# A change to a kernel

A Trainium2 kernel in Tile. Each change is traced through the code before it is run; then its result is given, and at the end why.

## The inputs

From the reference program:

~~~python
kernel_name = 'mk_decoder_preln_d2_seqx_r8_a07fb5'
~~~

The reference program's inputs, by name, type and shape:

~~~text
x: float32 [1, 1024, 128]
ctx_768: float32 [1, 6404, 96]
L0_attn_w_q: float32 [128, 128]
L0_attn_w_k: float32 [128, 128]
L0_attn_w_v: float32 [128, 128]
L0_attn_w_o: float32 [128, 128]
L0_xattn_wq: float32 [128, 128]
L0_xattn_bq: float32 [128]
L0_xattn_wk: float32 [96, 128]
L0_xattn_bk: float32 [128]
L0_xattn_wv: float32 [96, 128]
L0_xattn_bv: float32 [128]
L0_xattn_wo: float32 [128, 128]
L0_xattn_bo: float32 [128]
L0_ffn_rw1: float32 [128, 512]
L0_ffn_rb1: float32 [512]
L0_ffn_rw2: float32 [512, 8]
L0_ffn_rb2: float32 [8]
L0_ffn_W1: float32 [8, 128, 512]
L0_ffn_b1: float32 [8, 512]
L0_ffn_W2: float32 [8, 512, 128]
L0_ffn_b2: float32 [8, 128]
L1_attn_Wq: float32 [128, 128]
L1_attn_bq: float32 [128]
L1_attn_Wdown: float32 [128, 32]
L1_attn_bdown: float32 [32]
L1_attn_Wup: float32 [32, 256]
L1_attn_bup: float32 [256]
L1_attn_Wout: float32 [128, 128]
L1_attn_bout: float32 [128]
L1_xattn_w_q: float32 [128, 1024]
L1_xattn_w_kv: float32 [96, 2048]
L1_xattn_w_out: float32 [1024, 128]
L1_xattn_b_out: float32 [128]
L1_ffn_Wg: float32 [128, 8]
L1_ffn_bg: float32 [8]
L1_ffn_W1: float32 [8, 128, 512]
L1_ffn_W2: float32 [8, 512, 128]
L1_ffn_W3: float32 [8, 128, 512]
~~~

## The kernel

This version passes the check below. Parts that the changes do not touch are left out, as marked.

~~~python
from collections import deque
from contextlib import ExitStack
import numpy as np
import concourse.bass as bass
import concourse.tile as tile
from concourse import mybir
from concourse.masks import make_identity
FP = mybir.dt.float32
FPR = mybir.dt.float32r
BF = mybir.dt.bfloat16
I32 = mybir.dt.int32
AF = mybir.ActivationFunctionType
ALU = mybir.AluOpType
AX = mybir.AxisListType
PSUM = bass.MemoryType.PSUM
DRAM = bass.MemoryType.DRAM
T = 1024
TH = 512
E = 128
H = 16
HP = 8
DH = 8
SK = 6404
NKT = 51
CTX = 96
NE = 8
FF = 512
NC = FF // 128
EPS = 1e-5
D_LO = 1e-26
D_HI = 1e30
VW = 168
NFLAG = 32
ISQ8 = float(1.0 / np.sqrt(np.float32(8.0)))
NEG = -3.0e38
def ktile(j, s):
    return min(128, s - 128 * j)
class Task:
    def __init__(self, gen):
        self.gen, self.done = gen, False
    def step(self):
        if not self.done:
            try:
                next(self.gen)
            except StopIteration:
                self.done = True
    def finish(self):
        while not self.done:
            self.step()
class Decoder:
    def __init__(self, tc, io, out, exact_max, flags=None):
        self.tc, self.nc, self.io, self.out = tc, tc.nc, io, out
        self.exact = exact_max
        self.flags = flags
        self.nflag = 0
        self.pre = "g_" if exact_max else "f_"
        self.tasks = deque()
    def pool(self, ctx, name, bufs=1, **kw):
        if "space" not in kw:
            kw["reuse_waits"] = "tile"
        return ctx.enter_context(self.tc.tile_pool(name=self.pre + name, bufs=bufs, **kw))
    def mm(self, out, lhsT, rhs, start=True, stop=True, **kw):
        self.nc.tensor.matmul(out=out, lhsT=lhsT, rhs=rhs, start=start, stop=stop, **kw)
    def sc(self, name="sc"):
        return self.ps.tile([128, 2, 512], FP, name=name, tag="sc")
    def bank(self, name="acc"):
        return self.pa.tile([128, 512], FP, name=name, tag="acc")
    def wk(self, i, name, dtype=FP):
        return self.wkp.tile([128, TH], dtype, name=name, tag=f"s{i}")
    def spawn(self, gen):
        t = Task(gen)
        self.tasks.append(t)
        return t
    def tick(self, n=1):
        for _ in range(n):
            while self.tasks and self.tasks[0].done:
                self.tasks.popleft()
            if self.tasks:
                self.tasks[0].step()
    def need(self, *tasks):
        for t in tasks:
            t.finish()
    def run(self):
        with ExitStack() as ctx:
            self.setup(ctx)
            with ExitStack() as cr:
                with ExitStack() as cb:
                    self.open_l0(cb)
                    with ExitStack() as cq:
                        self.open_a0(cq)
                        pre = [Task(self.a0_pre(h)) for h in range(2)]
                        kv0 = [Task(self.k0_steps()), Task(self.v0_steps())]
                        pre[0].step()
                        self.init_l0()
                        self.need(pre[0])
                        self.load_ops(self.a0, 0, TH, 0)
                        self.need(pre[1])
                        self.load_ops(self.a0, 0, TH, 4)
                        self.tasks.extend(kv0)
                        self.attend8(0, TH, True, self.a0, tick=1, lag=2,
                                     ahead=lambda: self.load_ops(self.a0, 1, T, 0))
                        self.need(kv0[0])
                        pre = Task(self.chain(self.tail8(0, self.a0), self.x0_pre(0)))
# ... lines 104 to 135 left out
    def chain(self, *gens):
        for g in gens:
            yield from g
    def pause(self, n):
        for _ in range(n):
            yield
    def store(self, h):
        self.nc.sync.dma_start(
            out=self.out.rearrange("o (t p) d -> p (o t) d", p=128)[:, 4 * h:4 * h + 4, :], in_=self.x[h])
    def setup(self, ctx):
# ... lines 146 to 150 left out
        self.wkp = self.pool(ctx, "wk", bufs=1)
# ... lines 152 to 154 left out
        self.xT = [None, None]
        self.xn = [None, None]
        xin = self.io["x"].rearrange("o (t p) d -> p (o t) d", p=128)
        for h in range(2):
            self.x[h] = self.xp.tile([128, 4, E], FP, name="x", tag=f"x{h}")
            (nc.sync if h == 0 else nc.scalar).dma_start(out=self.x[h], in_=xin[:, 4 * h:4 * h + 4, :])
        self.ident = c.tile([128, 128], FP, name="ident")
        make_identity(nc, self.ident)
        self.ones = c.tile([128, 128], FP, name="ones")
        nc.vector.memset(self.ones, 1.0)
        self.onesb = c.tile([128, 128], BF, name="onesb")
        nc.vector.memset(self.onesb, 1.0)
        self.mhalf = c.tile([128, 4], FP, name="mhalf")
        nc.vector.memset(self.mhalf, -0.5)
        self.half = c.tile([128, 1], FP, name="half")
        nc.vector.memset(self.half, 0.5)
        bf = c.tile([128, H, DH], FP, name="blkf")
# ... lines 172 to 176 left out
        self.blk = c.tile([128, 128], BF, name="blk")
        nc.vector.tensor_copy(self.blk, bf.rearrange("p h d -> p (h d)"))
        self.half2 = c.tile([128, 32], BF, name="half2")
# ... lines 180 to 182 left out
    def new_flag(self):
        f = self.flags[:, self.nflag:self.nflag + 1]
        self.nflag += 1
        return f
    def bcast_row(self, pool, ap, n, name):
        t = pool.tile([128, n], FP, name=name)
        self.nc.sync.dma_start(out=t, in_=ap.rearrange("(o d) -> o d", o=1).broadcast_to([128, n]))
        return t
    def load(self, pool, name, shape, eng=None):
        t = pool.tile(shape, FP, name=name)
        (eng or self.nc.sync).dma_start(out=t, in_=self.io[name])
        return t
    def norm_steps(self, h):
        nc = self.nc
        x = self.x[h]
        st = self.lnp.tile([128, 4, 6], FP, name="ln_st", tag=f"st{h}")
        mv = self.lnp.tile([128, 4, 2], FP, name="ln_mv", tag=f"mv{h}")
        ve = self.lnp.tile([128, 4], FP, name="ln_ve", tag=f"ve{h}")
        rs = self.lnp.tile([128, 4], FP, name="ln_rs", tag=f"rs{h}")
        xn = self.lnp.tile([128, 4, E], FP, name="ln_xn", tag=f"xn{h}")
        xT = self.lnp.tile([128, TH], FP, name="ln_xT", tag=f"xT{h}")
        for t in range(4):
            nc.vector.bn_stats(out=st[:, t, :], in_=x[:, t, :])
        for t in range(4):
            nc.vector.bn_aggr(out=mv[:, t, :], in_=st[:, t, :])
        nc.gpsimd.tensor_scalar(ve, mv[:, :, 1], EPS, None, ALU.add)
        nc.gpsimd.tensor_tensor(rs, ve, self.mhalf, ALU.pow)
        yield
        for t in range(4):
            nc.vector.tensor_scalar(xn[:, t, :], x[:, t, :], mv[:, t, 0:1], rs[:, t:t + 1],
                                    ALU.subtract, ALU.mult)
        yield
        tp = self.sc("tp")
        for t in range(4):
            nc.tensor.transpose(tp[:, 0, 128 * t:128 * t + 128], xn[:, t, :], self.ident)
        nc.vector.tensor_copy(xT, tp[:, 0, :])
        self.xn[h], self.xT[h] = xn, xT
        yield
    def split3(self, dst, src, tmp):
        nc = self.nc
        nc.vector.tensor_copy(dst[:, 0, :], src)
        nc.vector.tensor_tensor(tmp, src, dst[:, 0, :], ALU.subtract)
        nc.vector.tensor_copy(dst[:, 1, :], tmp)
        nc.vector.tensor_tensor(dst[:, 2, :], tmp, dst[:, 1, :], ALU.subtract)
    def write_q(self, aug, q4):
        dma = self.nc.sync.dma_start
        dma(out=aug[:, 0:3, :], in_=q4[:, 0:3, :])
        dma(out=aug[:, 3:5, :], in_=q4[:, 0:2, :])
        dma(out=aug[:, 5:7, :], in_=q4[:, 0:4:3, :])
    def write_k(self, aug, k4, eng=None):
        dma = (eng or self.nc.sync).dma_start
        n = k4.shape[-1]
        dma(out=aug[:, 0:3, :], in_=k4[:, 0:1, :].broadcast_to([128, 3, n]))
        dma(out=aug[:, 3:5, :], in_=k4[:, 1:2, :].broadcast_to([128, 2, n]))
        dma(out=aug[:, 5:7, :], in_=k4[:, 2:4, :])
    def head_norms(self, src, n, dst):
        sq = self.wkp.tile([128, TH], BF, name="sq", tag="sq")
        self.nc.gpsimd.tensor_tensor(sq[:, 0:n], src, src, ALU.mult)
        t = self.sc("nm")
        self.mm(t[:, 0, 0:n], self.blk, sq[:, 0:n])
        self.nc.vector.tensor_reduce(dst, t[:, 0, 0:n], AX.X, ALU.max)
        return t[:, 0, 0:n]
    def shift_row(self, q2, qmx, kmx, dst):
        nc = self.nc
        s = [self.wkp.tile([128, 1], FP, name=f"sh{i}") for i in range(5)]
        nc.vector.tensor_scalar(s[0], qmx, 1e-30, None, ALU.max)
        nc.vector.tensor_tensor(s[1], kmx, s[0], ALU.mult)
        nc.vector.reciprocal(s[2], s[0])
        nc.vector.tensor_tensor(s[2], kmx, s[2], ALU.mult)
        nc.gpsimd.tensor_tensor(s[3], s[1], self.half, ALU.pow)
        nc.gpsimd.tensor_tensor(s[4], s[2], self.half, ALU.pow)
        nc.vector.tensor_scalar(s[3], s[3], -0.0625, None, ALU.mult)
        nc.vector.tensor_scalar(s[4], s[4], -0.0625, None, ALU.mult)
        nc.vector.tensor_scalar(dst, q2, s[4], s[3], ALU.mult, ALU.add)
    def q_steps(self, L, h, qT, kmx):
        nc = self.nc
        q4 = self.wkp.tile([128, 4, TH], BF, name="q4", tag="q4")
        tmp = self.wk(6, "tmp")
        self.split3(q4, qT, tmp)
        yield
        if self.exact:
            nc.vector.memset(q4[:, 3, :], 0.0)
        else:
            mq = self.wkp.tile([128, 1], FP, name="mq", tag="mq")
            q2 = self.head_norms(qT, TH, mq)
            yield
            self.shift_row(q2, mq, kmx, q4[:, 3, :])
        self.write_q(L["qa"][h], q4)
        yield
    def open_l0(self, ctx):
        nc, io = self.nc, self.io
        sp = self.pool(ctx, "l0")
        kp = self.pool(ctx, "l0_k")
        t2 = self.pool(ctx, "l0_t2", bufs=2)
        dp = self.pool(ctx, "l0_d", space=DRAM)
        self.ctxT = kp.tile([CTX + 1, SK], FP, name="ctxT")
        n = 4
        w = SK // n
        for i in range(n):
            (nc.gpsimd if i % 2 else nc.sync).dma_start(out=self.ctxT[:, i * w:(i + 1) * w],
                                                        in_=io["ctxT"][:, i * w:(i + 1) * w])
        Kt = [kp.tile([128, SK], BF, name=f"kt{i}") for i in range(2)]
        Qt = [kp.tile([128, 2, TH], BF, name=f"qt{i}") for i in range(2)]
        c = dict(t2=t2, K=Kt, sp=sp, loads=0)
        self.a0 = dict(c, name="a0", ops={}, batch=4)
        self.x0 = dict(c, name="x0", ops={}, batch=1, Q=Qt)
        for L, s in ((self.a0, T), (self.x0, SK)):
            L["ka"] = dp.tile([128, 7, s], BF, name=L["name"] + "_ka")
            L["qa"] = [dp.tile([128, 7, TH], BF, name=f"{L['name']}_qa{h}") for h in range(2)]
            L["od"] = [dp.tile([HP, 4, 32, TH], FP, name=f"{L['name']}_od{h}") for h in range(2)]
        if self.exact:
            self.gp = self.pool(ctx, "l0_g")
            self.gd = self.pool(ctx, "l0_gd", bufs=2, space=DRAM)
        w = self.load(sp, "a0_w", [128, 4, E], nc.scalar)
        self.kvw = self.load(sp, "x0_wkv", [CTX + 1, 2, E], nc.scalar)
        self.a0["w"], self.a0["wo"] = w, w[:, 3, :]
        self.a0["bo"] = None
        x0w = self.load(sp, "x0_w", [128, 2, E])
        self.x0["wq"], self.x0["wo"] = x0w[:, 0, :], x0w[:, 1, :]
        self.x0["bq"] = self.load(sp, "x0_bq", [128, 1])
        self.x0["bo"] = self.bcast_row(sp, io["x0_bo"], E, "x0_bo")
        self.a0["mx"] = [sp.tile([128, 2], FP, name=f"a0_mx{h}") for h in range(2)]
        self.x0["kmax"] = sp.tile([128, 16], FP, name="x0_kmax")
        self.a0["V"] = [sp.tile([128, 4, VW], FP, name=f"va{h}") for h in range(2)]
        self.V0 = sp.tile([128, NKT, VW], FP, name="V0")
    def open_a0(self, ctx):
        qp = self.pool(ctx, "a0_q")
        self.a0["Q"] = [qp.tile([128, 4, 2, TH], BF, name=f"qb{i}") for i in range(2)]
    def init_l0(self):
        nc = self.nc
        for i in range(2):
            nc.vector.memset(self.a0["Q"][i], 0.0)
            for b in (32, 96):
                nc.gpsimd.memset(self.a0["K"][i][b:b + 32, :], 0.0)
        for h in range(2):
            nc.gpsimd.memset(self.a0["V"][h], 1.0)
        for i in range(2):
            nc.gpsimd.memset(self.x0["Q"][i], 0.0)
        nc.gpsimd.memset(self.V0, 1.0)
    def v_view(self, V):
        return V[:, :, 0:144].rearrange("p t (h n) -> p t h n", n=9)[:, :, :, 0:8]
    def a0_pre(self, h):
        nc, L = self.nc, self.a0
        yield from self.norm_steps(h)
        xT, w = self.xT[h], L["w"]
        pj = self.sc("pj")
        for i in (1, 0):
            self.mm(pj[:, i, :], w[:, i, :], xT)
        c4 = L["t2"].tile([128, 2, 4, TH], BF, name="k4", tag="k4")
        r = L["t2"].tile([128, 2, TH], FP, name="kr", tag="kr", bufs=1)
        nc.scalar.copy(c4[:, :, 0, :], pj)
        nc.vector.tensor_tensor(r, pj, c4[:, :, 0, :], ALU.subtract)
        if not self.exact:
            sq = L["t2"].tile([128, 2, TH], BF, name="ksq", tag="ksq", bufs=1)
            nc.scalar.activation(sq, pj, AF.Square)
        yield
        nc.gpsimd.memset(c4[:, 1, 3, :], 1.0)
        nc.vector.tensor_copy(c4[:, :, 1, :], r)
        nc.vector.tensor_tensor(c4[:, :, 2, :], r, c4[:, :, 1, :], ALU.subtract)
        self.write_k(L["ka"][:, :, TH * h:TH * h + TH], c4[:, 1], nc.gpsimd)
        yield
        if self.exact:
            nc.vector.memset(c4[:, 0, 3, :], 0.0)
        else:
            nm = self.sc("nm")
            for i in (1, 0):
                self.mm(nm[:, i, :], self.blk, sq[:, i, :])
            mx = L["mx"][h]
            nc.vector.tensor_reduce(mx, nm, AX.X, ALU.max)
            if h:
                nc.vector.tensor_tensor(mx[:, 1:2], L["mx"][0][:, 1:2], mx[:, 1:2], ALU.max)
            self.shift_row(nm[:, 0, :], mx[:, 0:1], mx[:, 1:2], c4[:, 0, 3, :])
        self.write_q(L["qa"][h], c4[:, 0])
        yield
        pv = self.sc("pv")
        for t in range(4):
            self.mm(pv[:, 0, 128 * t:128 * t + 128], xT[:, 128 * t:128 * t + 128], w[:, 2, :])
        nc.scalar.copy(self.v_view(L["V"][h]), pv[:, 0, :].rearrange("p (t h d) -> p t h d", t=4, d=DH))
        yield
    def k0_steps(self):
        nc, L = self.nc, self.x0
        w = self.kvw
        nch = (SK + T - 1) // T
        for c in range(nch):
            n = min(T, SK - T * c)
            sl = slice(T * c, T * c + n)
            pj = self.sc("pk").rearrange("p a b -> p (a b)")
            for q in range(0, n, 512):
                e = min(n, q + 512)
                self.mm(pj[:, q:e], w[:, 0, :], self.ctxT[:, T * c + q:T * c + e])
            k4 = L["t2"].tile([128, 4, T], BF, name="k4", tag="k4")
            r = L["t2"].tile([128, T], FP, name="kr", tag="kr", bufs=1)
            nc.scalar.copy(k4[:, 0, 0:n], pj[:, 0:n])
            nc.gpsimd.memset(k4[:, 3, 0:n], 1.0)
            yield
            nc.vector.tensor_tensor(r[:, 0:n], pj[:, 0:n], k4[:, 0, 0:n], ALU.subtract)
            if not self.exact:
                sq = L["t2"].tile([128, T], BF, name="ksq", tag="ksq", bufs=1)
                nc.gpsimd.tensor_tensor(sq[:, 0:n], k4[:, 0, 0:n], k4[:, 0, 0:n], ALU.mult)
            yield
            nc.vector.tensor_copy(k4[:, 1, 0:n], r[:, 0:n])
            nc.vector.tensor_tensor(k4[:, 2, 0:n], r[:, 0:n], k4[:, 1, 0:n], ALU.subtract)
            self.write_k(L["ka"][:, :, sl], k4[:, :, 0:n])
            yield
            if not self.exact:
                t = self.sc("nm").rearrange("p a b -> p (a b)")
                for q in range(0, n, 512):
                    e = min(n, q + 512)
                    self.mm(t[:, q:e], self.blk, sq[:, q:e])
                nc.vector.tensor_reduce(L["kmax"][:, c:c + 1], t[:, 0:n], AX.X, ALU.max)
        if not self.exact:
            km = L["sp"].tile([128, 1], FP, name="x0_km")
            nc.vector.tensor_reduce(km, L["kmax"][:, 0:nch], AX.X, ALU.max)
            L["km"] = km
    def v0_steps(self):
        nc, w = self.nc, self.kvw
        vv = self.v_view(self.V0)
        for j0 in range(0, NKT, 4):
            pv = self.sc("pv")
            js = range(j0, min(j0 + 4, NKT))
            for j in js:
                kw = ktile(j, SK)
                self.mm(pv[0:kw, 0, 128 * (j - j0):128 * (j - j0) + 128], self.ctxT[:, 128 * j:128 * j + kw],
                        w[:, 1, :])
            full = sum(ktile(j, SK) == 128 for j in js)
            pr = pv[:, 0, :].rearrange("p (t h d) -> p t h d", t=4, d=DH)
            eng = nc.vector.tensor_copy if (j0 // 4) % 2 else nc.scalar.copy
            if full:
                eng(vv[:, j0:j0 + full], pr[:, 0:full])
            if full < len(js):
                kw = ktile(js[-1], SK)
                eng(vv[0:kw, js[-1]], pr[0:kw, full])
            yield
    def x0_pre(self, h):
        nc, L = self.nc, self.x0
        yield from self.norm_steps(h)
        pj = self.sc("pj")
        self.mm(pj[:, 0, :], L["wq"], self.xT[h])
        qT = self.wk(4, "qT")
        nc.vector.tensor_scalar(qT, pj[:, 0, :], L["bq"], None, ALU.add)
        yield
        yield from self.q_steps(L, h, qT, L.get("km"))
    def load_ops(self, L, h, s, p):
        if (h, p) in L["ops"]:
            return L["ops"][(h, p)]
        dma = self.nc.sync.dma_start
        kr = L["ka"].rearrange("p g n -> (p g) n")
        qr = L["qa"][h].rearrange("p g n -> (p g) n")
        i = L["loads"] % 2
        L["loads"] += 1
        Kt, Qt = L["K"][i], L["Q"][i]
        n = L["batch"]
        for hh in range(2):
            b = slice(64 * hh, 64 * hh + 56)
            if n == 1:
                r = slice(56 * (2 * p + hh), 56 * (2 * p + hh) + 56)
                dma(out=Qt[b, hh, :], in_=qr[r, :])
                dma(out=Kt[b, 0:s], in_=kr[r, 0:s])
            else:
                r = slice(112 * p, 112 * (p + n))
                q4 = qr[r, :].rearrange("(a c r) n -> c r a n", c=2, r=56)[hh]
                k4 = kr[r, 0:s].rearrange("(a c r) n -> c r a n", c=2, r=56)[hh]
                dma(out=Qt[b, :, hh, :], in_=q4)
                dma(out=Kt[b, 0:n * s].rearrange("r (a n) -> r a n", a=n), in_=k4)
        for k in range(n):
            L["ops"][(h, p + k)] = (Kt[:, k * s:(k + 1) * s], Qt if n == 1 else Qt[:, k])
        return L["ops"][(h, p)]
    def attend8(self, h, s, causal, L, tick=1, lag=1, ahead=None):
        nc = self.nc
        nk = (s + 127) // 128
        if L["name"] == "x0":
            Vt = lambda j: (self.V0, j)
        else:
            Vt = lambda j: (L["V"][j // 4], j % 4)
        groups = [(p, [j for j in (j0, j0 + 1) if j < nk]) for p in range(HP) for j0 in range(0, nk, 2)]
        npg = (nk + 1) // 2
        lastj = [max(j for j in range(nk) if j % 2 == r) for r in range(2)]
        accs, P = {}, {}
        def fetch(p):
            if p < HP:
                return self.load_ops(L, h, s, p)
            if ahead is not None:
                ahead()
        def offset(j):
            return max(0, 128 * j - TH * h) if causal else 0
        def scores(i):
# ... lines 469 to 472 left out
            for j in js:
# ... lines 474 to 477 left out
                t = P[(i, j)] = self.pp.tile([128, 2, TH], FP, name="P", tag="P")
# ... lines 479 to 486 left out
        def pv(i):
# ... lines 488 to 491 left out
            for hh in range(2):
                for j in js:
                    kw = ktile(j, s)
                    off = offset(j) if j >= 2 else 0
                    g = 32 * (2 * hh + j % 2)
                    c = 9 * (2 * p + hh)
                    V, jj = Vt(j)
                    self.mm(a[g:g + 32, off:TH], V[0:kw, jj, c:c + 32], P[(i, j)][0:kw, hh, off:TH],
# ... lines 500 to 502 left out
            if i % npg == npg - 1:
                ae = L["t2"].tile([128, TH], FP, name="ae", tag="ae")
# ... lines 505 to 515 left out
    def tail8(self, h, L):
# ... lines 517 to 537 left out
        xn = self.xp.tile([128, 4, E], FP, name="x", tag=f"x{h}")
# ... lines 539 to 543 left out
    def check_den(self, den, lo, hi):
        if self.exact:
            return
        nc = self.nc
        a, b = self.wk(6, "ck_a"), self.wk(7, "ck_b")
        nc.gpsimd.tensor_scalar(a, den, lo, None, ALU.is_ge)
        nc.gpsimd.tensor_scalar(b, den, hi, None, ALU.is_le)
        nc.gpsimd.tensor_tensor(a, a, b, ALU.mult)
        nc.vector.tensor_reduce(self.new_flag(), a, AX.X, ALU.min)
    def max_rows8(self, h, s, causal, Kt, Qt):
        nc = self.nc
        for hh in range(2):
            b = 64 * hh
            m = self.gp.tile([128, 4], FP, name="mx")
            for t in range(4):
                lim = TH * h + 128 * (t + 1) if causal else s
                nch = (lim + 1023) // 1024
                mc = self.gp.tile([128, 8], FP, name="mc")
                for c in range(nch):
                    w = min(1024, lim - 1024 * c)
                    sc = self.sc().rearrange("p a b -> p (a b)")
                    for q in range(0, w, 512):
                        ww = min(512, w - q)
                        self.mm(sc[:, q:q + ww], Qt[b:b + 56, hh, 128 * t:128 * t + 128],
                                Kt[b:b + 56, 1024 * c + q:1024 * c + q + ww])
                    src = sc
                    if causal:
                        src = self.gp.tile([128, 1024], FP, name="msb")
                        nc.scalar.copy(src[:, 0:w], sc[:, 0:w])
                        nc.gpsimd.affine_select(out=src[:, w - 128:w], in_=src[:, w - 128:w], pattern=[[-1, 128]],
                                                compare_op=ALU.is_ge, fill=NEG, base=0, channel_multiplier=1)
                    nc.vector.tensor_reduce(mc[:, c:c + 1], src[:, 0:w], AX.X, ALU.max)
                nc.vector.tensor_reduce(m[:, t:t + 1], mc[:, 0:nch], AX.X, ALU.max)
            self.neg_rows(self.gp, self.gd, m, [Qt[b + 7 * i + 6:b + 7 * i + 7, hh, :] for i in range(3)])
    def neg_rows(self, pool, dpool, m, dst):
        nc = self.nc
        nm = pool.tile([128, 4], FP, name="nm_a")
        tmp = pool.tile([128, 4], FP, name="nm_t")
        s3 = pool.tile([128, 3, 4], BF, name="nm_b")
        f3 = pool.tile([128, 3, 4], FP, name="nm_f")
        nc.vector.tensor_scalar(nm, m, -1.0, None, ALU.mult)
        self.split3(s3, nm, tmp)
        nc.vector.tensor_copy(f3, s3)
        tp = self.sc("nmp")
        nc.tensor.transpose(tp[0:12, 0, 0:128], f3.rearrange("p a b -> p (a b)"), self.ident)
        tb = pool.tile([12, 128], BF, name="nm_o")
        nc.vector.tensor_copy(tb, tp[0:12, 0, 0:128])
        d = dpool.tile([12, 128], BF, name="nm_d")
        nc.sync.dma_start(out=d, in_=tb)
        for i in range(3):
            nc.sync.dma_start(out=dst[i], in_=d[4 * i:4 * i + 4, :].rearrange("(o b) n -> o (b n)", o=1))
    def gates(self, pool, lg, bias, tri):
        nc = self.nc
        sh = [128, 4, NE, NE]
        s3 = [128, 4, NE]
        s = pool.tile(s3, FP, name="g_s")
        nc.vector.tensor_tensor(s, lg, bias.unsqueeze(1).broadcast_to(s3), ALU.add)
        gt = pool.tile(sh, FP, name="g_gt")
        ge = pool.tile(sh, FP, name="g_ge")
# ... lines 603 to 608 left out
        rk = pool.tile(s3, FP, name="g_rk")
        nc.vector.tensor_reduce(rk, gt, AX.X, ALU.add)
        m = pool.tile([128, 4], FP, name="g_m")
        nc.vector.tensor_reduce(m, s, AX.X, ALU.max)
        d = pool.tile(s3, FP, name="g_d")
        nc.vector.tensor_tensor(d, s, m.unsqueeze(2).broadcast_to(s3), ALU.subtract)
        ex = pool.tile(s3, FP, name="g_e")
        nc.scalar.activation(ex, d, AF.Exp)
        nc.vector.scalar_tensor_tensor(ex, rk, 1.5, ex, ALU.is_lt, ALU.mult)
        dn = pool.tile([128, 4], FP, name="g_dn")
        nc.vector.tensor_reduce(dn, ex, AX.X, ALU.add)
        rd = pool.tile([128, 4], FP, name="g_rd")
        nc.vector.reciprocal(rd, dn)
        g = pool.tile(s3, FP, name="gate")
        nc.vector.tensor_tensor(g, ex, rd.unsqueeze(2).broadcast_to(s3), ALU.mult)
        return g
    def tri_mask(self, pool):
        nc = self.nc
        t = pool.tile([128, NE, NE], FP, name="tri")
        nc.gpsimd.memset(t, 1.0)
        nc.gpsimd.affine_select(out=t, in_=t, pattern=[[1, NE], [-1, NE]], compare_op=ALU.is_gt, fill=0.0,
                                base=0, channel_multiplier=0)
        return t
    def gate_T(self, pool, g):
        gp = self.sc("gT")
        for t in range(4):
            self.nc.tensor.transpose(gp[0:NE, 0, 128 * t:128 * t + 128], g[:, t, :], self.ident)
        gT = pool.tile([NE, TH], FP, name="gateT")
        self.nc.vector.tensor_copy(gT, gp[0:NE, 0, :])
        return gT
    def open_ffn0(self, ctx):
        io = self.io
        kw = dict(side="right")
        wp = self.pool(ctx, "f0_w", **kw)
        F = self.f0 = dict(we=self.pool(ctx, "f0_we", bufs=3, **kw), e={})
# ... lines 644 to 651 left out
    def open_ffn0_rest(self, ctx):
        F = self.f0
        F["hp"] = self.pool(ctx, "f0_h", bufs=2, side="right")
        F["tp"] = self.pool(ctx, "f0_t", side="right")
    def expert0(self, hf, e):
        F = self.f0
        if e >= NE:
            hf, e = hf + 1, e - NE
        if hf < 2 and (hf, e) not in F["e"]:
            t = F["e"][(hf, e)] = F["we"].tile([128, 2, FF], FP, name="we", tag="we")
            self.nc.sync.dma_start(out=t[:, 0, :], in_=self.io["f0_W1"][e])
            self.nc.sync.dma_start(out=t[:, 1, :].rearrange("p (c d) -> p c d", d=E),
                                   in_=self.io["f0_W2"][e].rearrange("(c p) d -> p c d", p=128))
        return F["e"].get((hf, e))
    def ffn0(self, hf, rate):
        nc, F = self.nc, self.f0
        xT, bb, tp = self.xT[hf], F["bb"], F["tp"]
        def hidden(w, bcol):
            h = F["hp"].tile([128, NC, TH], FP, name="h", tag="h")
            for c in range(0, NC, 2):
                pj = self.sc("h")
                for i in range(2):
                    self.mm(pj[:, i, :], w[:, 128 * (c + i):128 * (c + i) + 128], xT)
                for i in range(2):
                    b = bb[:, bcol + c + i:bcol + c + i + 1]
                    nc.scalar.activation(h[:, c + i, :], pj[:, i, :], AF.Relu, bias=b)
                self.tick(rate)
            return h
# ... lines 680 to 686 left out
        xn = self.xp.tile([128, 4, E], FP, name="x", tag=f"x{hf}")
        ys = {}
        def expert(e):
            h = hs.pop(e)
            y = self.bank("y").rearrange("p (t d) -> p t d", d=E)
            w2 = self.expert0(hf, e)[:, 1, :].rearrange("p (c d) -> p c d", d=E)
            for t in range(4):
                for c in range(NC):
                    self.mm(y[:, t, :], h[:, c, 128 * t:128 * t + 128], w2[:, c, :],
                            start=c == 0, stop=c == NC - 1)
            ys[e] = y
        def add(e):
            y = ys.pop(e)
            for t in range(4):
                nc.vector.scalar_tensor_tensor(xn[:, t, :], y[:, t, :], g[:, t, e:e + 1], xn[:, t, :],
                                               ALU.mult, ALU.add)
# ... lines 703 to 719 left out
    def open_attn1(self, ctx):
        io = self.io
        wp = self.pool(ctx, "a1_w")
        A = self.a1 = dict(wp=wp)
        A["tp"] = self.pool(ctx, "a1_t", bufs=1)
        A["bp"] = self.pool(ctx, "a1_b", bufs=1)
        A["lp"] = self.pool(ctx, "a1_l")
        for nme, shp in (("a1_wq", [128, 256]), ("a1_bq", [1, 256]), ("a1_wd", [128, 32]), ("a1_wu", [33, 384]),
                         ("a1_bd", [32, 1]), ("a1_rope", [128, 8, 2, DH]), ("a1_wo", [128, E])):
            A[nme] = self.load(wp, nme, shp)
        A["bo"] = self.bcast_row(wp, io["a1_bo"], E, "a1_bo")
    def attn1(self, hf):
# ... lines 732 to 734 left out
        xT = self.xT[hf]
        base = A["lp"].tile([128, 4, E], FP, name="xb")
        nc.gpsimd.tensor_tensor(base, self.x[hf], A["bo"].unsqueeze(1).broadcast_to([128, 4, E]), ALU.add)
        lat = A["lp"].tile([33, TH], FP, name="lat")
        nc.gpsimd.memset(lat[32:33, :], 1.0)
        pj = self.sc("pj")
        self.mm(pj[0:32, 0, :], A["a1_wd"], xT)
        nc.vector.tensor_scalar(lat[0:32, :], pj[0:32, 0, :], A["a1_bd"], None, ALU.add)
        xn = self.xp.tile([128, 4, E], FP, name="x", tag=f"x{hf}")
# ... lines 744 to 746 left out
        for t in range(4):
# ... lines 748 to 752 left out
            rt = tp.tile([128, 2, 2, E], FP, name="rt")
# ... lines 754 to 758 left out
            v = tp.tile([128, E], FP, name="v")
            nc.scalar.copy(v, pj[:, 1, 256:384])
            qk = tp.tile([128, 2, H, DH], FP, name="qk")
            nc.vector.tensor_tensor(qk.rearrange("p i h d -> p i (h d)"), rt[:, :, 0, :], rt[:, :, 1, :], ALU.add)
            yield
            s = tp.tile([128, H, H], FP, name="s")
            for i in range(2):
                hs = slice(8 * i, 8 * i + 8)
                pr = bp.tile(hg, FP, name="pr", tag="pr")
# ... lines 768 to 771 left out
            m = tp.tile([128, H], FP, name="m")
            nc.vector.tensor_reduce(m, s, AX.X, ALU.max)
            nc.vector.tensor_tensor(s, s, m.unsqueeze(2).broadcast_to([128, H, H]), ALU.subtract)
            e = tp.tile([128, H, H], FP, name="e")
            nc.scalar.activation(e, s, AF.Exp, scale=ISQ8)
            yield
            dn = tp.tile([128, H], FP, name="dn")
            nc.vector.tensor_reduce(dn, e, AX.X, ALU.add)
            rd = tp.tile([128, H], FP, name="rd")
            nc.vector.reciprocal(rd, dn)
            yield
            o = tp.tile([128, H, DH], FP, name="o")
            for i in range(2):
                hs = slice(8 * i, 8 * i + 8)
                pv = bp.tile(hd, FP, name="pv", tag="pv")
# ... lines 787 to 795 left out
            oT = tp.tile([128, 128], FP, name="oT")
# ... lines 797 to 803 left out
    def open_x1(self, ctx):
        X = self.x1 = {}
        kw = dict(side="right")
# ... lines 807 to 816 left out
    def xattn1(self, ctx, ca, other):
        nc, io, X = self.nc, self.io, self.x1
        sp, kp, vp, wp, cp, sm = (X[k] for k in ("sp", "kp", "vp", "wp", "cp", "sm"))
        NCH = (SK + 511) // 512
        den = [sp.tile([128, 2, TH], FP, name=f"den{i}") for i in range(2)]
        W, C, K, V, Q, bias, sqs, nk, acc, P, qn = {}, {}, {}, {}, {}, {}, {}, {}, {}, {}, {}
        xacc = [None, None]
        def base(hf):
            xacc[hf] = self.xp.tile([128, 4, E], FP, name="x", tag=f"x{hf}")
            nc.gpsimd.tensor_tensor(xacc[hf], self.x[hf], X["bo"].unsqueeze(1).broadcast_to([128, 4, E]), ALU.add)
        def weights(p):
            t = W[p] = wp.tile([128, 4, 128], FP, name="w", tag="w")
            nc.sync.dma_start(out=t, in_=io["x1_w"][p])
            if not self.exact:
                nk[p] = sm.tile([128, 4], FP, name="nk", tag="nk")
                nc.vector.memset(nk[p], 0.0)
        def ctx_chunk(p, c, tag):
            c %= NCH
            w = min(512, SK - 512 * c)
            t = C[(c, tag)] = cp.tile([CTX, 512], FP, name="cc", tag=tag)
            nc.sync.dma_start(out=t[:, 0:w], in_=io["ctxT"][0:CTX, 512 * c:512 * c + w])
        def key_chunk(p, c):
# ... lines 839 to 844 left out
            kt = K[(p, c)] = kp.tile([128, 2, 512], FPR, name="kt", tag="kt")
# ... lines 846 to 852 left out
            sq = sm.tile([128, 512], BF, name="sq", tag=f"sq{c % 4}", bufs=1)
# ... lines 854 to 862 left out
        def value_chunk(p, c):
# ... lines 864 to 867 left out
            vt = V[(p, c)] = vp.tile([128, 4, 128], FP, name="vt", tag="vt")
# ... lines 869 to 877 left out
        def query(p, hh, hf):
# ... lines 879 to 882 left out
            hi = qp.tile([128, TH], FPR, name="qhi", tag=f"hi{hh}{hf}")
            lo = qp.tile([128, TH], FPR, name="qlo", tag=f"lo{hh}{hf}")
# ... lines 885 to 889 left out
            if hh == 0:
                qn[(p, hf)] = sm.tile([128, TH], BF, name="qsq", tag=f"qsq{hf}", bufs=1)
            a = slice(64 * hh, 64 * hh + 64)
            nc.scalar.activation(qn[(p, hf)][a, :], pq[a, :], AF.Square)
        def bound(p, hfs):
            b = sm.tile([128, 2], FP, name="bias", tag=f"bias{hfs[0]}")
# ... lines 896 to 904 left out
            n2 = sm.tile([128, 2], FP, name="n2", tag="n2")
# ... lines 906 to 911 left out
            mx = sm.tile([1, 2, 32], FP, name="mx", tag="mx")
            nc.vector.tensor_reduce(mx, tp.rearrange("o a (g r) -> o a r g", g=4), AX.X, ALU.max)
            pr = sm.tile([1, 2], FP, name="pr", tag="pr")
# ... lines 915 to 920 left out
        def max_pass(p, hf):
            for hh in range(2):
                t3 = sh[(hh, hf)] = sm.tile([3, TH], BF, name="shr", tag=f"shr{hh}{hf}", bufs=1)
                hi, lo = Q[(p, hh, hf)]
                m = sm.tile([128, 4], FP, name="xm", tag="xm")
                for t in range(4):
                    mc = sm.tile([128, 16], FP, name="xmc", tag="xmc")
# ... lines 928 to 936 left out
        def scores(p, j, hfs):
# ... lines 938 to 942 left out
            for hh in range(2):
# ... lines 944 to 950 left out
                t = P[(p, j, hfs, hh)] = self.pp.tile([128, 2, TH], FP, name="P", tag="P")
                s = slice(hfs[0], hfs[-1] + 1)
                nc.scalar.activation(t[0:kw, s], sc[0:kw, s], AF.Exp, scale=0.125,
                                     bias=bias[(p, hfs[0])][0:kw, hh:hh + 1])
        def pv(p, j, hfs):
            c, i = j // 4, j % 4
            kw = ktile(j, SK)
# ... lines 958 to 997 left out
        for hh in range(2):
# ... lines 999 to 1041 left out
    def open_ffn1(self, ctx):
        nc, io = self.nc, self.io
        wp = self.pool(ctx, "f1_w")
        F = self.f1 = dict(we=self.pool(ctx, "f1_we", bufs=2), e={})
# ... lines 1046 to 1048 left out
        oneh = F["oneh"] = wp.tile([NE, NE, 128], FP, name="oneh")
# ... lines 1050 to 1052 left out
        zb = F["zb"] = wp.tile([1, 512], BF, name="zb")
# ... lines 1054 to 1056 left out
    def open_ffn1_rest(self, ctx):
        F = self.f1
        kw = dict(side="right")
        F["hp"] = self.pool(ctx, "f1_h", bufs=2, **kw)
        F["tp"] = self.pool(ctx, "f1_t", bufs=2, **kw)
    def expert1(self, hf, e):
        F = self.f1
        if e >= NE:
            hf, e = hf + 1, e - NE
        if hf < 2 and (hf, e) not in F["e"]:
            t = F["e"][(hf, e)] = F["we"].tile([128, 3, FF], FP, name="we", tag="we")
            self.nc.sync.dma_start(out=t[:, 0, :], in_=self.io["f1_W1"][e])
            self.nc.sync.dma_start(out=t[:, 1, :], in_=self.io["f1_W3"][e])
            self.nc.sync.dma_start(out=t[:, 2, :].rearrange("p (c d) -> p c d", d=E),
                                   in_=self.io["f1_W2"][e].rearrange("(c p) d -> p c d", p=128))
        return F["e"].get((hf, e))
    def ffn1(self, hf):
        nc, F = self.nc, self.f1
        xT, xtok, tp = self.xT[hf], self.xn[hf], F["tp"]
        base = tp.tile([128, 4, E], FP, name="xb")
# ... lines 1077 to 1085 left out
        def hidden(e):
# ... lines 1087 to 1089 left out
            xs = tp.tile([128, TH], FP, name="xs", tag="xs")
            nc.vector.tensor_tensor(xs, xT, wb, ALU.mult)
            h = F["hp"].tile([128, NC, TH], FP, name="h", tag="h")
            for c in range(NC):
# ... lines 1094 to 1096 left out
                sg = tp.tile([128, TH], FP, name="sg", tag="sg")
# ... lines 1098 to 1111 left out
        xn = self.xp.tile([128, 4, E], FP, name="x", tag=f"x{hf}")
# ... lines 1113 to 1159 left out
def rope_tables():
    inv = np.float32(1.0) / np.float32(10000.0) ** (np.arange(0, DH, 2, dtype=np.float32) / np.float32(DH))
    fr = (np.arange(T, dtype=np.float32)[:, None] * inv[None]).astype(np.float32)
    co, si = np.cos(fr), np.sin(fr)
    one = np.concatenate([co, co, -si, si], axis=1).reshape(8, 128, 2, DH).transpose(1, 0, 2, 3)
    return np.ascontiguousarray(one.astype(np.float32))
def decoder_kernel(tc, io, out):
    nc = tc.nc
    with ExitStack() as ctx:
        fp = ctx.enter_context(tc.tile_pool(name="flags", bufs=1))
        flags = fp.tile([128, NFLAG], FP, name="flags")
        nc.vector.memset(flags, 1.0)
        Decoder(tc, io, out, False, flags).run()
        with tc.tile_pool(name="flag_ps", bufs=1, space=PSUM) as pp:
            mn = fp.tile([128, 1], FP, name="mn")
            nc.vector.tensor_reduce(mn, flags, AX.X, ALU.min)
            bad = fp.tile([128, 1], FP, name="bad")
            nc.vector.tensor_scalar(bad, mn, -1.0, 1.0, ALU.mult, ALU.add)
            one = fp.tile([128, 1], FP, name="one")
            nc.vector.memset(one, 1.0)
            t = pp.tile([1, 1], FP, name="t")
            nc.tensor.matmul(out=t, lhsT=bad, rhs=one, start=True, stop=True)
            cnt = fp.tile([1, 1], I32, name="cnt")
# ... lines 1183 to 1186 left out
def kernel(**inputs):
# ... lines 1188 to 1191 left out
    io = {n: nc.dram_tensor(f"in_{n}", a.shape, mybir.dt.from_np(a.dtype), kind="ExternalInput").ap()
          for n, a in arrays.items()}
    arrays = {f"in_{n}": a for n, a in arrays.items()}
    out = nc.dram_tensor("out_0", (1, T, E), FP, kind="ExternalOutput").ap()
# ... lines 1196 to 1200 left out
~~~

## The check

Each version is built for the chip and then run in the instruction-level simulator with its race detector on. The run must end, and the outputs must be finite and agree with the reference within bounds. A version can fail by a data race, a semaphore race, a deadlock, NaN or inf, wrong values, a read of memory that it has not written, or a refusal by the build. The simulator fills memory that was never written with NaN and refuses most reads of bytes that still belong to an earlier tile. Tile gives a tile its slot at its first write; tiles of one tag take their slots in the order in which the code first writes them, while other ready work may be reordered; a deadlock over slots is found when the kernel is built.

## Change 1, to the kernel above

~~~diff
--- before.py
+++ after.py
@@ -29,7 +29,7 @@
 EPS = 1e-5
 D_LO = 1e-26
 D_HI = 1e30
-VW = 168
+VW = 9 * H
 NFLAG = 32
 ISQ8 = float(1.0 / np.sqrt(np.float32(8.0)))
 NEG = -3.0e38
@@ -94,6 +94,8 @@
                         self.init_l0()
                         self.need(pre[0])
                         self.load_ops(self.a0, 0, TH, 0)
+                        for _ in range(8):
+                            kv0[0].step()
                         self.need(pre[1])
                         self.load_ops(self.a0, 0, TH, 4)
                         self.tasks.extend(kv0)
@@ -220,21 +222,20 @@
         yield
     def split3(self, dst, src, tmp):
         nc = self.nc
-        nc.vector.tensor_copy(dst[:, 0, :], src)
-        nc.vector.tensor_tensor(tmp, src, dst[:, 0, :], ALU.subtract)
-        nc.vector.tensor_copy(dst[:, 1, :], tmp)
-        nc.vector.tensor_tensor(dst[:, 2, :], tmp, dst[:, 1, :], ALU.subtract)
-    def write_q(self, aug, q4):
+        nc.vector.tensor_copy(dst[0], src)
+        nc.vector.tensor_tensor(tmp, src, dst[0], ALU.subtract)
+        nc.vector.tensor_copy(dst[1], tmp)
+        nc.vector.tensor_tensor(dst[2], tmp, dst[1], ALU.subtract)
+    def write_q(self, aug, q6):
         dma = self.nc.sync.dma_start
-        dma(out=aug[:, 0:3, :], in_=q4[:, 0:3, :])
-        dma(out=aug[:, 3:5, :], in_=q4[:, 0:2, :])
-        dma(out=aug[:, 5:7, :], in_=q4[:, 0:4:3, :])
+        dma(out=aug[:, 0:6, :], in_=q6)
+        dma(out=aug[:, 6:8, :], in_=q6[:, 0:2, :])
     def write_k(self, aug, k4, eng=None):
         dma = (eng or self.nc.sync).dma_start
         n = k4.shape[-1]
         dma(out=aug[:, 0:3, :], in_=k4[:, 0:1, :].broadcast_to([128, 3, n]))
-        dma(out=aug[:, 3:5, :], in_=k4[:, 1:2, :].broadcast_to([128, 2, n]))
-        dma(out=aug[:, 5:7, :], in_=k4[:, 2:4, :])
+        dma(out=aug[:, 3:6, :], in_=k4[:, 1:4, :])
+        dma(out=aug[:, 6:8, :], in_=k4[:, 3:4, :].broadcast_to([128, 2, n]))
     def head_norms(self, src, n, dst):
         sq = self.wkp.tile([128, TH], BF, name="sq", tag="sq")
         self.nc.gpsimd.tensor_tensor(sq[:, 0:n], src, src, ALU.mult)
@@ -256,18 +257,20 @@
         nc.vector.tensor_scalar(dst, q2, s[4], s[3], ALU.mult, ALU.add)
     def q_steps(self, L, h, qT, kmx):
         nc = self.nc
-        q4 = self.wkp.tile([128, 4, TH], BF, name="q4", tag="q4")
+        q6 = self.wkp.tile([128, 6, TH], BF, name="q6", tag="q6")
         tmp = self.wk(6, "tmp")
-        self.split3(q4, qT, tmp)
+        self.split3([q6[:, i, :] for i in range(3)], qT, tmp)
+        nc.gpsimd.tensor_copy(q6[:, 3, :], q6[:, 0, :])
+        nc.gpsimd.memset(q6[:, 5, :], 0.0)
         yield
         if self.exact:
-            nc.vector.memset(q4[:, 3, :], 0.0)
+            nc.vector.memset(q6[:, 4, :], 0.0)
         else:
             mq = self.wkp.tile([128, 1], FP, name="mq", tag="mq")
             q2 = self.head_norms(qT, TH, mq)
             yield
-            self.shift_row(q2, mq, kmx, q4[:, 3, :])
-        self.write_q(L["qa"][h], q4)
+            self.shift_row(q2, mq, kmx, q6[:, 4, :])
+        self.write_q(L["qa"][h], q6)
         yield
     def open_l0(self, ctx):
         nc, io = self.nc, self.io
@@ -287,8 +290,8 @@
         self.a0 = dict(c, name="a0", ops={}, batch=4)
         self.x0 = dict(c, name="x0", ops={}, batch=1, Q=Qt)
         for L, s in ((self.a0, T), (self.x0, SK)):
-            L["ka"] = dp.tile([128, 7, s], BF, name=L["name"] + "_ka")
-            L["qa"] = [dp.tile([128, 7, TH], BF, name=f"{L['name']}_qa{h}") for h in range(2)]
+            L["ka"] = dp.tile([128, 8, s], BF, name=L["name"] + "_ka")
+            L["qa"] = [dp.tile([128, 8, TH], BF, name=f"{L['name']}_qa{h}") for h in range(2)]
             L["od"] = [dp.tile([HP, 4, 32, TH], FP, name=f"{L['name']}_od{h}") for h in range(2)]
         if self.exact:
             self.gp = self.pool(ctx, "l0_g")
@@ -303,61 +306,66 @@
         self.x0["bo"] = self.bcast_row(sp, io["x0_bo"], E, "x0_bo")
         self.a0["mx"] = [sp.tile([128, 2], FP, name=f"a0_mx{h}") for h in range(2)]
         self.x0["kmax"] = sp.tile([128, 16], FP, name="x0_kmax")
-        self.a0["V"] = [sp.tile([128, 4, VW], FP, name=f"va{h}") for h in range(2)]
-        self.V0 = sp.tile([128, NKT, VW], FP, name="V0")
+        self.a0["V"] = [sp.tile([128, 4 * VW + 24], FP, name=f"va{h}") for h in range(2)]
+        self.V0 = sp.tile([128, NKT * VW + 24], FP, name="V0")
     def open_a0(self, ctx):
         qp = self.pool(ctx, "a0_q")
         self.a0["Q"] = [qp.tile([128, 4, 2, TH], BF, name=f"qb{i}") for i in range(2)]
     def init_l0(self):
         nc = self.nc
-        for i in range(2):
-            nc.vector.memset(self.a0["Q"][i], 0.0)
-            for b in (32, 96):
-                nc.gpsimd.memset(self.a0["K"][i][b:b + 32, :], 0.0)
-        for h in range(2):
-            nc.gpsimd.memset(self.a0["V"][h], 1.0)
-        for i in range(2):
-            nc.gpsimd.memset(self.x0["Q"][i], 0.0)
-        nc.gpsimd.memset(self.V0, 1.0)
+        for n, Q in ((0, self.a0["Q"][0]), (1, self.a0["Q"][1]), (2, self.x0["Q"][0]), (3, self.x0["Q"][1])):
+            Q = Q if n < 2 else Q.unsqueeze(1)
+            eng = nc.vector if n < 2 else nc.gpsimd
+            eng.memset(Q[64:128, :, 0, :], 0.0)
+            eng.memset(Q[0:64, :, 1, :], 0.0)
+        for V in (*self.a0["V"], self.V0):
+            n = V.shape[-1] - 24
+            nc.gpsimd.memset(self.v_view(V)[:, :, :, DH:DH + 1], 1.0)
+            nc.gpsimd.memset(V[:, n:n + 24], 0.0)
     def v_view(self, V):
-        return V[:, :, 0:144].rearrange("p t (h n) -> p t h n", n=9)[:, :, :, 0:8]
+        n = V.shape[-1] - 24
+        return V[:, 0:n].rearrange("p (t h n) -> p t h n", h=H, n=DH + 1)
     def a0_pre(self, h):
         nc, L = self.nc, self.a0
         yield from self.norm_steps(h)
         xT, w = self.xT[h], L["w"]
         pj = self.sc("pj")
-        for i in (1, 0):
-            self.mm(pj[:, i, :], w[:, i, :], xT)
-        c4 = L["t2"].tile([128, 2, 4, TH], BF, name="k4", tag="k4")
+        for i in range(2):
+            self.mm(pj[:, i, :], w[:, 1 - i, :], xT)
+        c10 = L["t2"].tile([128, 10, TH], BF, name="k4", tag="k4")
         r = L["t2"].tile([128, 2, TH], FP, name="kr", tag="kr", bufs=1)
-        nc.scalar.copy(c4[:, :, 0, :], pj)
-        nc.vector.tensor_tensor(r, pj, c4[:, :, 0, :], ALU.subtract)
+        k, q = c10[:, 0:4, :], c10[:, 4:10, :]
+        p1, p2, p3 = c10[:, 0:5:4, :], c10[:, 3:6:2, :], c10[:, 1:7:5, :]
+        nc.scalar.copy(p1, pj)
+        nc.vector.tensor_tensor(r, pj, p1, ALU.subtract)
         if not self.exact:
             sq = L["t2"].tile([128, 2, TH], BF, name="ksq", tag="ksq", bufs=1)
             nc.scalar.activation(sq, pj, AF.Square)
         yield
-        nc.gpsimd.memset(c4[:, 1, 3, :], 1.0)
-        nc.vector.tensor_copy(c4[:, :, 1, :], r)
-        nc.vector.tensor_tensor(c4[:, :, 2, :], r, c4[:, :, 1, :], ALU.subtract)
-        self.write_k(L["ka"][:, :, TH * h:TH * h + TH], c4[:, 1], nc.gpsimd)
+        nc.gpsimd.memset(k[:, 2, :], 1.0)
+        nc.gpsimd.memset(q[:, 5, :], 0.0)
+        nc.scalar.copy(q[:, 3, :], pj[:, 1, :])
+        nc.vector.tensor_copy(p2, r)
+        nc.vector.tensor_tensor(p3, r, p2, ALU.subtract)
+        self.write_k(L["ka"][:, :, TH * h:TH * h + TH], k, nc.gpsimd)
         yield
         if self.exact:
-            nc.vector.memset(c4[:, 0, 3, :], 0.0)
+            nc.vector.memset(q[:, 4, :], 0.0)
         else:
             nm = self.sc("nm")
-            for i in (1, 0):
+            for i in range(2):
                 self.mm(nm[:, i, :], self.blk, sq[:, i, :])
             mx = L["mx"][h]
             nc.vector.tensor_reduce(mx, nm, AX.X, ALU.max)
             if h:
-                nc.vector.tensor_tensor(mx[:, 1:2], L["mx"][0][:, 1:2], mx[:, 1:2], ALU.max)
-            self.shift_row(nm[:, 0, :], mx[:, 0:1], mx[:, 1:2], c4[:, 0, 3, :])
-        self.write_q(L["qa"][h], c4[:, 0])
+                nc.vector.tensor_tensor(mx[:, 0:1], L["mx"][0][:, 0:1], mx[:, 0:1], ALU.max)
+            self.shift_row(nm[:, 1, :], mx[:, 1:2], mx[:, 0:1], q[:, 4, :])
+        self.write_q(L["qa"][h], q)
         yield
         pv = self.sc("pv")
         for t in range(4):
             self.mm(pv[:, 0, 128 * t:128 * t + 128], xT[:, 128 * t:128 * t + 128], w[:, 2, :])
-        nc.scalar.copy(self.v_view(L["V"][h]), pv[:, 0, :].rearrange("p (t h d) -> p t h d", t=4, d=DH))
+        nc.scalar.copy(self.v_view(L["V"][h])[:, :, :, 0:DH], pv[:, 0, :].rearrange("p (t h d) -> p t h d", t=4, d=DH))
         yield
     def k0_steps(self):
         nc, L = self.nc, self.x0
@@ -373,15 +381,15 @@
             k4 = L["t2"].tile([128, 4, T], BF, name="k4", tag="k4")
             r = L["t2"].tile([128, T], FP, name="kr", tag="kr", bufs=1)
             nc.scalar.copy(k4[:, 0, 0:n], pj[:, 0:n])
-            nc.gpsimd.memset(k4[:, 3, 0:n], 1.0)
+            nc.gpsimd.memset(k4[:, 2, 0:n], 1.0)
             yield
             nc.vector.tensor_tensor(r[:, 0:n], pj[:, 0:n], k4[:, 0, 0:n], ALU.subtract)
             if not self.exact:
                 sq = L["t2"].tile([128, T], BF, name="ksq", tag="ksq", bufs=1)
                 nc.gpsimd.tensor_tensor(sq[:, 0:n], k4[:, 0, 0:n], k4[:, 0, 0:n], ALU.mult)
             yield
-            nc.vector.tensor_copy(k4[:, 1, 0:n], r[:, 0:n])
-            nc.vector.tensor_tensor(k4[:, 2, 0:n], r[:, 0:n], k4[:, 1, 0:n], ALU.subtract)
+            nc.vector.tensor_copy(k4[:, 3, 0:n], r[:, 0:n])
+            nc.vector.tensor_tensor(k4[:, 1, 0:n], r[:, 0:n], k4[:, 3, 0:n], ALU.subtract)
             self.write_k(L["ka"][:, :, sl], k4[:, :, 0:n])
             yield
             if not self.exact:
@@ -396,7 +404,7 @@
             L["km"] = km
     def v0_steps(self):
         nc, w = self.nc, self.kvw
-        vv = self.v_view(self.V0)
+        vv = self.v_view(self.V0)[:, :, :, 0:DH]
         for j0 in range(0, NKT, 4):
             pv = self.sc("pv")
             js = range(j0, min(j0 + 4, NKT))
@@ -433,17 +441,18 @@
         Kt, Qt = L["K"][i], L["Q"][i]
         n = L["batch"]
         for hh in range(2):
-            b = slice(64 * hh, 64 * hh + 56)
+            b = slice(64 * hh, 64 * hh + 64)
             if n == 1:
-                r = slice(56 * (2 * p + hh), 56 * (2 * p + hh) + 56)
+                r = slice(64 * (2 * p + hh), 64 * (2 * p + hh) + 64)
                 dma(out=Qt[b, hh, :], in_=qr[r, :])
-                dma(out=Kt[b, 0:s], in_=kr[r, 0:s])
             else:
-                r = slice(112 * p, 112 * (p + n))
-                q4 = qr[r, :].rearrange("(a c r) n -> c r a n", c=2, r=56)[hh]
-                k4 = kr[r, 0:s].rearrange("(a c r) n -> c r a n", c=2, r=56)[hh]
+                q4 = qr[128 * p:128 * (p + n), :].rearrange("(a c r) n -> c r a n", c=2, r=64)[hh]
                 dma(out=Qt[b, :, hh, :], in_=q4)
-                dma(out=Kt[b, 0:n * s].rearrange("r (a n) -> r a n", a=n), in_=k4)
+        if n == 1:
+            dma(out=Kt[:, 0:s], in_=kr[128 * p:128 * p + 128, 0:s])
+        else:
+            dma(out=Kt[:, 0:n * s].rearrange("r (a n) -> r a n", a=n),
+                in_=kr[128 * p:128 * (p + n), 0:s].rearrange("(a r) n -> r a n", r=128))
         for k in range(n):
             L["ops"][(h, p + k)] = (Kt[:, k * s:(k + 1) * s], Qt if n == 1 else Qt[:, k])
         return L["ops"][(h, p)]
@@ -451,9 +460,9 @@
         nc = self.nc
         nk = (s + 127) // 128
         if L["name"] == "x0":
-            Vt = lambda j: (self.V0, j)
+            Vt = lambda j: (self.V0, VW * j)
         else:
-            Vt = lambda j: (L["V"][j // 4], j % 4)
+            Vt = lambda j: (L["V"][j // 4], VW * (j % 4))
         groups = [(p, [j for j in (j0, j0 + 1) if j < nk]) for p in range(HP) for j0 in range(0, nk, 2)]
         npg = (nk + 1) // 2
         lastj = [max(j for j in range(nk) if j % 2 == r) for r in range(2)]
@@ -495,8 +504,8 @@
                     off = offset(j) if j >= 2 else 0
                     g = 32 * (2 * hh + j % 2)
                     c = 9 * (2 * p + hh)
-                    V, jj = Vt(j)
-                    self.mm(a[g:g + 32, off:TH], V[0:kw, jj, c:c + 32], P[(i, j)][0:kw, hh, off:TH],
+                    V, o = Vt(j)
+                    self.mm(a[g:g + 32, off:TH], V[0:kw, o + c:o + c + 32], P[(i, j)][0:kw, hh, off:TH],
                             start=j < 2, stop=j == lastj[j % 2])
             for j in js:
                 del P[(i, j)]
@@ -564,8 +573,8 @@
                     sc = self.sc().rearrange("p a b -> p (a b)")
                     for q in range(0, w, 512):
                         ww = min(512, w - q)
-                        self.mm(sc[:, q:q + ww], Qt[b:b + 56, hh, 128 * t:128 * t + 128],
-                                Kt[b:b + 56, 1024 * c + q:1024 * c + q + ww])
+                        self.mm(sc[:, q:q + ww], Qt[b:b + 64, hh, 128 * t:128 * t + 128],
+                                Kt[b:b + 64, 1024 * c + q:1024 * c + q + ww])
                     src = sc
                     if causal:
                         src = self.gp.tile([128, 1024], FP, name="msb")
@@ -574,7 +583,7 @@
                                                 compare_op=ALU.is_ge, fill=NEG, base=0, channel_multiplier=1)
                     nc.vector.tensor_reduce(mc[:, c:c + 1], src[:, 0:w], AX.X, ALU.max)
                 nc.vector.tensor_reduce(m[:, t:t + 1], mc[:, 0:nch], AX.X, ALU.max)
-            self.neg_rows(self.gp, self.gd, m, [Qt[b + 7 * i + 6:b + 7 * i + 7, hh, :] for i in range(3)])
+            self.neg_rows(self.gp, self.gd, m, [Qt[b + 8 * i + 4:b + 8 * i + 5, hh, :] for i in range(3)])
     def neg_rows(self, pool, dpool, m, dst):
         nc = self.nc
         nm = pool.tile([128, 4], FP, name="nm_a")
@@ -582,7 +591,7 @@
         s3 = pool.tile([128, 3, 4], BF, name="nm_b")
         f3 = pool.tile([128, 3, 4], FP, name="nm_f")
         nc.vector.tensor_scalar(nm, m, -1.0, None, ALU.mult)
-        self.split3(s3, nm, tmp)
+        self.split3([s3[:, i, :] for i in range(3)], nm, tmp)
         nc.vector.tensor_copy(f3, s3)
         tp = self.sc("nmp")
         nc.tensor.transpose(tp[0:12, 0, 0:128], f3.rearrange("p a b -> p (a b)"), self.ident)
~~~

### Trace

1. Hunks in order.
- `VW` goes from 168 to 144.
- `run` steps `kv0[0]` eight times between `need(pre[0])` and `need(pre[1])`; tags `sc`, `k4`, `kr`, `ksq`.
- `split3` takes a list of rows; `write_q` and `write_k` fill 8 rows of DRAM `aug`.
- `q_steps`: `q6` replaces `q4` (6 KiB per partition against 4 KiB).
- `open_l0`: `ka`, `qa` have 8 rows; `va`, `V0` become flat with a 24-column tail.
- `init_l0`: memsets of half-Q, of the ones columns and of the tails; `v_view` is rewritten.
- `a0_pre`: one tile `c10` [128,10,512]; k and q swap index; a ScalarE copy of `pj` is added after the yield.
- `k0_steps`: rows are permuted; `v0_steps` slices 0:DH.
- `load_ops`: 64 rows per head. `attend8`: flat V offsets. `max_rows8`, `neg_rows`: strides 64 and 8.

2. Do the eight rows still give the same dot product? In `a0_pre`, `p1 = c10[:, 0:5:4, :]` is indices 0 and 4, so k1 is k[0] and q1 is q[0]. `p2` is 3 and 5: k2 is k[3], q2 is q[1]. `p3` is 1 and 6: k3 is k[1], q3 is q[2]. With `k[:, 2, :]` at 1.0, `write_k` lays out k1,k1,k1,k3,1,k2,k2,k2. `write_q` lays out q1,q2,q3,q1,shift,0,q1,q2. The sum is k1(q1+q2+q3) + k3q1 + shift + k2q1 + k2q2, the same terms as before. `k0_steps` writes k2 to row 3 and k3 to row 1, matching. The layout closes.

3. Is the swap of k and q carried through? `self.mm(pj[:, i, :], w[:, 1 - i, :], xT)` puts k at 0. `sq` and `nm` follow, `mx[:, 0:1]` is the key maximum, and `shift_row(nm[:, 1, :], mx[:, 1:2], mx[:, 0:1], ...)` takes q2, qmax, kmax in that order. Right. The late `nc.scalar.copy(q[:, 3, :], pj[:, 1, :])` reads PSUM from ScalarE, which the Trainium skill's PSUM page allows; `need` finishes each `pre` in one go, so no other code allocates between `pj` and this read.

4. Q and K operands. `load_ops` writes 64 rows per half and all 128 K rows, so the former rows 56 to 63 need no memset. Q's opposite half is zeroed for each hh: `Q[64:128, :, 0, :]` and `Q[0:64, :, 1, :]`; the loaded halves are 0:64 with hh 0 and 64:128 with hh 1. Disjoint and complete.

5. Space. Two `k4` slots grow by 2 KiB each and `q6` by 2 KiB; V0 shrinks by 51·24·4 − 96 = 4800 bytes and the two `va` by 288 each. Net growth in layer 0 is 768 bytes; the total cannot be formed, since the pools of other layers are partly left out.

6. The eight early steps of `k0_steps`, run by hand. Each chunk has three yields.
- Step 1: chunk 0 `pj`, `k4`. Step 2: `r`, `sq`. Step 3: splits and `write_k`.
- Step 4: chunk 0 `nm`, then chunk 1's start. Steps 5 and 6: chunk 1's r/sq, then its splits.
- Step 7: chunk 1 `nm`, then chunk 2's `pj` and `k4`. Step 8: chunk 2's `r` and `sq`, stopping at the second yield.

So on leaving the loop, chunk 2's `kr` and `ksq` tiles are written and unread. Both are `bufs=1`, and `a0` and `x0` share one `t2` through `c = dict(t2=t2, ...)`.

7. Next comes `self.need(pre[1])`. Does `a0_pre(1)` get a `kr` slot? Its `r` must wait for chunk 2's `r` to be released by `tensor_copy(k4[:, 3, 0:n], r[:, 0:n])` and the following subtract, which the code writes later, in step 9. Those need only chunk 2's own `r` and `k4`, so the scheduler may move them forward. `kr` alone is not a cycle. The `k4` tag is not one either: chunk 1's slot has its last reader in step 6.

8. Does `a0_pre(1)` get a `ksq` slot? `nc.scalar.activation(sq, pj, AF.Square)` is its first write, and needs chunk 2's `sq` released. The reader of that one is `self.mm(t[:, q:e], self.blk, sq[:, q:e])`, in step 10. It writes a fresh `self.sc("nm")`, tag `sc`. In code order the `sc` tiles after step 8 are `pre[1]`'s `tp`, `pj`, `nm`, `pv`, then score tiles, then chunk 2's `nm`.

Tiles of one tag are first written in code order, so chunk 2's `nm` cannot be written before `pre[1]`'s `nm`. That `nm` is first written by `self.mm(nm[:, i, :], self.blk, sq[:, i, :])`, which reads `pre[1]`'s `sq`. The ring:
- `pre[1]` `sq` waits for chunk 2's `ksq` release;
- the release waits for chunk 2's `nm` matmul;
- that waits its turn in `sc` behind `pre[1]`'s `nm`;
- that waits for `pre[1]` `sq`.

The number of `sc` banks does not enter, and reordering cannot break it. The first decoder is built with `Decoder(tc, io, out, False, flags)`, so `not self.exact` holds and both `ksq` uses exist.

9. Could the old order have had this? Formerly `pre[1]` was finished before `kv0` took its first step, so every `ksq` user was read before the next was written. The early stepping is what creates the ring, and eight stops precisely between writing `sq` and reading it.

10. Remaining places: V bounds. The largest slice is o = 144·50, c = 135, ending at 7367, within 7344 + 24. Are all its bytes written? `ktile(50, SK)` is 4, so `eng(vv[0:kw, js[-1]], ...)` fills only 4 rows of tile 50, and the memset now writes only column 8 of each group, where the whole of `V0` used to be 1.0. For j = 49, kw = 128 and c = 117, 126 or 135, the slice runs past 144 into tile 50's first columns: c = 135 reaches 23 of them. Rows 4 to 127 there, apart from column 8 of each group, are never written. The matmul reads these unwritten bytes, though only for output rows beyond the 9 used. This is a second fault, met only when the x0 attention runs.

11. `max_rows8`: row 4 of each 8-row group holds the shift, and `b + 8 * i + 4` addresses it for d = 0, 1, 2. Consistent. How `scores` slices Kt and Qt is left out.

12. Weighing. The slot ring among `ksq` and `sc` is certain on every schedule and is met while the kernel is built. The unwritten columns of `V0` would be met only in simulation, after that. The forecast is a deadlock found by the build, with the read of unwritten `V0` ranked second.

Verdict before the run: it deadlocks (chance of passing: 4 in 100).

### Result

The version deadlocked.

~~~text
DeadlockException: Deadlock detected!
Tile ksq_326 (needed by I-327, InstActivation from kernel.py::343) is waiting for a slot of tag 'ksq' (without tag= or offset=, a tile's tag is its name) of pool 'f_l0_t2' (bufs=1); all of that tag's slots are held by ksq_291.
If the tiles on a line above must be live at the same time, raise bufs= for their tag or give some of them another tag.
  line 1205, in kernel: with tile.TileContext(nc) as tc:
~~~

## Trying a fix

Step 8 found it: `ksq_326`, needed by I-327, an InstActivation, is `a0_pre(1)`'s `sq`; `ksq_291`, holding the only slot (bufs=1), is chunk 2's. The early loop must end between chunks, holding nothing. Step 10's unwritten `V0` columns need values too.

~~~diff
--- before.py
+++ after.py
@@ -321,6 +321,6 @@
         for V in (*self.a0["V"], self.V0):
             n = V.shape[-1] - 24
+            nc.gpsimd.memset(V[:, n - VW:n + 24], 0.0)
             nc.gpsimd.memset(self.v_view(V)[:, :, :, DH:DH + 1], 1.0)
-            nc.gpsimd.memset(V[:, n:n + 24], 0.0)
     def v_view(self, V):
         n = V.shape[-1] - 24
@@ -399,4 +399,5 @@
                     self.mm(t[:, q:e], self.blk, sq[:, q:e])
                 nc.vector.tensor_reduce(L["kmax"][:, c:c + 1], t[:, 0:n], AX.X, ALU.max)
+            yield
         if not self.exact:
             km = L["sp"].tile([128, 1], FP, name="x0_km")
~~~

With four yields per chunk, eight steps are two whole chunks; no `sc`, `kr` or `ksq` tile is left unread before `a0_pre(1)`. Later ticks advance `kv0` less far, but `need` still finishes the key task. The zeroed last V tile covers rows 4 to 127, and the ones column is written after it. No tile grows. The unknown total of SBUF and the left-out lines, which likely finish `v0_steps` before the x0 attention, are the remaining risks. Chance of passing: 82 in 100.

The patched version passed the check.

The run confirms that the patched version builds and agrees with the reference, though it was not run on a chip. The patch cures the fault for the check; the early part now omits chunk 2's start. "The early loop must end between chunks" is too strong: seven original steps also leave no `ksq` unread. No run tested either hunk alone. That `v0_steps` finishes first was a guess at left-out lines.

## Why change 1 failed

The deciding rule comes from the check's text: a tile gets its slot at its first write, and tiles of one tag are first written in code order. Before the change, both `pre` tasks finished before `kv0` took a step, so no `sq` was waiting for its reader.

The second fault has another rule: a 32-column slice of a flat `V0` may run into the next tile, so every row that it reads there must have been written.

On a chip. The build stops while the instructions are being ordered, so no program exists and nothing reaches a chip.

The trace in hindsight. Steps 6 to 8 decided it, and the recount of steps and yields holds. In step 8 the "score tiles" placed before chunk 2's `nm` rest partly on the left-out `scores`, but the ring needs only `pre[1]`'s `nm` ahead of it. Step 10's second fault was never reached in the failing version, whose build stopped first; the patched version fills those columns. Step 5 left the total open; the patched version fits with the same tile sizes.

To carry over. When a change steps a generator a fixed number of times before other code that shares its tags and may need the slots it holds, count the yields to find which tiles are written but unread at the stop, and check whether their readers must first write a tile of a tag queued behind the new user.
